# A change to a kernel

A Trainium2 kernel in raw Bass. Each change is traced through the code before it is run; then its result is given, and at the end why.

## The inputs

From the reference program:

~~~python
kernel_name = 'mk_vit_tower_postln_d1_tok_img256_r4_4946d8'
~~~

The reference program's inputs, by name, type and shape:

~~~text
x: float32 [32, 64, 64, 1]
L0_tok_p_w: float32 [3, 32]
L0_tok_p_b: float32 [32]
L0_tok_fw1: float32 [4, 32, 32, 12, 12, 2]
L0_tok_fw2: float32 [4, 32, 32, 12, 12, 2]
L0_tok_w_w: float32 [4, 32, 32]
L0_tok_w_b: float32 [4, 32]
L0_tok_bn_g: float32 [4, 32]
L0_tok_bn_b: float32 [4, 32]
L0_tok_q_w: float32 [32, 1]
L0_tok_q_b: float32 [1]
L0_attn_Wq: float32 [4, 64, 64]
L0_attn_Wk: float32 [4, 64, 64]
L0_attn_Wv: float32 [4, 64, 64]
L0_attn_Wo: float32 [4, 64, 64]
L0_attn_bo: float32 [4, 64]
L0_attn_ln1_g: float32 [4, 64]
L0_attn_ln1_b: float32 [4, 64]
L0_attn_W1: float32 [4, 64, 256]
L0_attn_b1: float32 [4, 256]
L0_attn_W2: float32 [4, 256, 64]
L0_attn_b2: float32 [4, 64]
L0_attn_ln2_g: float32 [4, 64]
L0_attn_ln2_b: float32 [4, 64]
L0_ffn_sW1: float32 [64, 64]
L0_ffn_sb1: float32 [64]
L0_ffn_sW2: float32 [64, 128]
L0_ffn_sb2: float32 [128]
L0_ffn_sW3: float32 [128, 64]
L0_ffn_sb3: float32 [64]
L0_ffn_eW1: float32 [4, 64, 128]
L0_ffn_eb1: float32 [4, 128]
L0_ffn_eW2: float32 [4, 128, 64]
L0_ffn_eb2: float32 [4, 64]
L0_ffn_eW3: float32 [4, 64, 64]
L0_ffn_eb3: float32 [4, 64]
L0_ffn_gW: float32 [64, 4]
L0_ffn_gb: float32 [4]
~~~

## The kernel

This version passes the check below. Parts that the changes do not touch are left out, as marked.

~~~python
import itertools
import numpy as np
import concourse.bass as bass
from concourse import mybir
from contextlib import ExitStack
LAYERS = 4
BATCH = 32
S = 64
CH = 32
MODES = 12
Q = 32
P = 128
# ... lines 13 to 17 left out
GRID_X, GRID_Y, GRID_ALL = 0, 128, 256
L_X, L_Y, L_PIXELS, L_SPECTRA, L_WEIGHTS, L_TURNED, L_ALL = 0, 128, 256, 512, 560, 608, 736
# ... lines 20 to 23 left out
def constants():
# ... lines 25 to 32 left out
    fwd_y = np.tile(both_y.reshape(2, Q, Q).transpose(1, 0, 2).reshape(Q, 2 * Q), (4, 1))
# ... lines 34 to 36 left out
    freq = np.stack([np.arange(MODES), S - np.concatenate([[MODES], np.arange(1, MODES)])])
    fwd_x = np.zeros((2, 2, 2, 2, 4, 8, 2, 2, Q))
    for layout in range(2):
        for xh in range(2):
            for i in range(4):
                for k in range(8):
                    angle = two_pi * x_of(layout, i, 8 * xh + k) * freq
# ... lines 44 to 50 left out
    for layout in range(2):
        x = np.array([x_of(layout, i, 4 * j + r) for i in range(4) for r in range(4) for j in range(4)])
        angle = two_pi * freq[:, :, None] * x
# ... lines 54 to 70 left out
    table = np.concatenate([
        fwd_y, front_y.reshape(P, 2 * Q),
        fwd_x.reshape(4, P, P).transpose(1, 0, 2).reshape(P, 4 * P),
        inv_x.reshape(2, P, P).transpose(1, 0, 2).reshape(P, 2 * P), inv_y.reshape(P, P), average, first, pick, sign], axis=1).astype(np.float32)
    line = np.linspace(0.0, 1.0, S, dtype=np.float32)
    grid = np.zeros((P, GRID_ALL), np.float32)
    grid[1, GRID_X:GRID_X + S] = line[[x_of(0, i, 4 * j + r) for i in range(4) for r in range(4) for j in range(4)]]
    grid[3, GRID_X:GRID_X + S] = 1.0
    grid[2, GRID_X + S:GRID_X + 2 * S] = 1.0
    with_grid = inv_y.copy()
    for t in range(4):
        with_grid[t, 0, MODES // 2, 0, t % 2] = 1.0
        with_grid[t, 0, MODES // 2, 1, t % 2] = line
    grid[:, GRID_Y:GRID_Y + P] = with_grid.reshape(P, P)
    lines = line.astype(np.float64)
    wave_x = np.exp(-1j * two_pi * np.outer(freq.reshape(2 * MODES), y)).reshape(2, MODES, S)
    wave_y = np.exp(-1j * two_pi * np.outer(ky, y))
    one = np.ones(S)
    grid_spec = np.zeros((2, 2, MODES, 2, 3, MODES))
    for f, (fx, fy) in enumerate(((lines, one), (one, lines), (one, one))):
        both = np.einsum("jk,m->jkm", wave_x @ fx, wave_y @ fy)
        for b in range(2):
            grid_spec[:, 0, :, b, f] = both.real
# ... lines 94 to 100 stand in the diff
    kh, i, k = np.meshgrid(np.arange(2), np.arange(4), np.arange(8), indexing="ij")
    x = (16 * i + 8 * kh + k).ravel()
    angle = two_pi * np.outer(freq.ravel(), x)
    for b in range(2):
        out[64 * b:64 * b + 2 * MODES, L_X + S * b:L_X + S * (b + 1)] = np.cos(angle)
        out[64 * b + Q:64 * b + Q + 2 * MODES, L_X + S * b:L_X + S * (b + 1)] = -np.sin(angle)
    for ky in range(MODES):
        pair, par = ky // 2, ky % 2
        wave = two_pi * ky * np.arange(S)
        weight = (1.0 if ky == 0 else 2.0) / (S * S)
        row = Q * (pair % 4) + 4 * (pair // 4) + 2 * par
        out[row, L_Y:L_Y + 2 * S] = weight * np.concatenate([np.cos(wave), np.sin(wave)])
        out[row + 1, L_Y:L_Y + 2 * S] = weight * np.concatenate([-np.sin(wave), np.cos(wave)])
    pixels = np.zeros((4, CH, 8, 4, 8))
    for q in range(4):
        for r in range(8):
            pixels[q, :, r, q, r] = 1.0
    out[:, L_PIXELS:L_PIXELS + 256] = pixels.reshape(P, 256)
    spectra = np.zeros((4, CH, MODES // 2, 2, 4))
    for pair in range(MODES // 2):
        for part in range(4):
            spectra[part, :, pair, pair // 4, part] = 1.0
    out[:, L_SPECTRA:L_SPECTRA + 48] = spectra.reshape(P, 48)
    weights = np.zeros((2, 2, CH, C_ALL))
    modes = 4.0 / (BATCH * float(S) ** 4)
    weights[:, :, :, C_CROSS:C_CROSS + 6] = 4.0 * modes
    weights[:, :, :, C_ENERGY:C_ENERGY + 6] = 2.0 * modes
    weights[0, :, :, C_CROSS] = 2.0 * modes
    weights[0, :, :, C_ENERGY] = 0.5 * modes
    weights[0, 0, :, C_PAIRS], weights[0, 1, :, C_PAIRS] = modes, -modes
    weights[0, 0, :, C_SELF], weights[0, 1, :, C_SELF] = 0.5 * modes, -0.5 * modes
    weights[:, :, :, C_SQUARES:C_SQUARES + 32] = 4.0 / (BATCH * S * S)
    weights[0, 0, :, C_MEAN:C_MEAN + 2] = 4.0 / (BATCH * S * S)
    out[:, L_WEIGHTS:L_WEIGHTS + C_ALL] = weights.reshape(P, C_ALL)
    return out.astype(np.float32)
def tower_layout(x, p_w, p_b, fw1, fw2, w_w, w_b, bn_g, bn_b, q_w, q_b):
    image = x.reshape(BATCH, S, S)
    where = np.array([[x_of(0, i, k) for k in range(16)] for i in range(4)])
    pixels = image[:, where, :].transpose(1, 2, 0, 3).reshape(4, 16 * BATCH * S)
    halves = image.reshape(PAIRS, 2, S, S)[:, :, where.reshape(4, 2, 8), :]
    turned = halves.transpose(1, 5, 3, 0, 2, 4).reshape(P, 2 * PAIRS * Q)
    lift = np.zeros((4, CH, 4, Q), np.float32)
    lift[0, :, :, 0:3] = p_w.T[:, None, :]
    lift[0, :, :, 3] = p_b[:, None]
    conv = np.tile(w_w.transpose(1, 0, 2).reshape(CH, LAYERS * CH), (4, 1))
    params = np.concatenate([w_b.T, bn_g.T, bn_b.T, q_w, np.broadcast_to(q_b, (CH, 1))], axis=1)
    order = np.concatenate([[0], np.arange(MODES - 1, 0, -1)])
    parts = np.stack([fw1, fw2[:, :, :, order]]).transpose(1, 5, 0, 2, 4, 6, 3)
    modes = np.stack([parts, parts[..., ::-1, :]], axis=3).reshape(LAYERS * MODES, P, 2 * MODES * CH)
    turned_back = np.zeros((P, 4 * CH), np.float32)
    turned_back[0:CH] = np.tile(w_w[LAYERS - 1].T, (1, 4))
# ... lines 152 to 157 stand in the diff
    ACT = mybir.ActivationFunctionType
    L = LAYERS
    RING = 4
    KW = MODES * 2 * CH
    KYP = MODES // 2
    OCT = 4
    QUADS = 8
    UNITS = 4 * OCT
    FU = PAIRS // 2
    BLK = 16 * 2 * S
    with ExitStack() as ctx:
        def sb(name, shape):
# ... lines 170 to 178 stand in the diff
        lift_w = sb("lift_w", [P, 4 * CH])
        lift_col = sb("lift_col", [P, 4])
        grid_t = sb("grid_t", [P, GRID_ALL])
        m_pixels = sb("m_pixels", [P, 8 * Q])
        m_spectra = sb("m_spectra", [P, 48])
        stats = sb("stats", [P, 4 * UNITS, 6])
        small = sb("small", [P, 24])
        ps = ctx.enter_context(nc.psum_tensor("ps", [P, 4096], f32))
        fwd_y = tab[:, T_FWD_Y:T_FWD_Y + 2 * Q]
        front_y = tab[:, T_FRONT_Y:T_FRONT_Y + 2 * Q]
        fwd_x = [[tab[:, T_FWD_X + P * (2 * a + r):T_FWD_X + P * (2 * a + r + 1)] for r in range(2)] for a in range(2)]
        inv_x = [tab[:, T_INV_X + P * a:T_INV_X + P * (a + 1)] for a in range(2)]
        inv_y = tab[:, T_INV_Y:T_INV_Y + P]
        sign = tab[:, T_SIGN:T_SIGN + 1]
        average = tab[:, T_AVERAGE:T_AVERAGE + P]
        first = tab[:, T_FIRST:T_FIRST + P]
        lift = wts[:, W_LIFT:W_LIFT + P]
        conv_w = [wts[:, W_CONV + CH * l:W_CONV + CH * (l + 1)] for l in range(L)]
        w_bias, bn_gain, bn_bias = ([wts[:, W_PARAMS + L * k + l:W_PARAMS + L * k + l + 1] for l in range(L)] for k in range(3))
        q_gain, q_bias = (wts[:, W_PARAMS + 3 * L + i:W_PARAMS + 3 * L + i + 1] for i in range(2))
        Vk = V[:, :].rearrange("p (k n) -> p k n", k=16)
        Vm = V[:, :].rearrange("p (m r n) -> p m r n", m=4, r=4)
        T = [A[:, BLK * i:BLK * (i + 1)] for i in range(3)]
        Y = A[:, 6144:8192]
        G = [A[:, 2048 * i:2048 * (i + 1)] for i in range(4)]
        T3 = A[:, 0:6144].rearrange("p (s k b h c) -> p b h s k c", s=3, k=16, b=2, h=2)
        W = [(r_ky[:, KW * k:KW * (k + 1)] if k < RING else A[:, KW * (k - RING):KW * (k - RING + 1)])
             .rearrange("p (k n) -> p k n", n=2 * CH) for k in range(MODES)]
        l_turned, room = A[:, 6144:7168], A[:, 7168:8192]
        l_spec, l_fixed, l_grid = room[:, 0:192], room[:, 192:576], room[:, 576:576 + 3 * MODES]
        l_waves, l_yt = MZ[:, 4096:4096 + 3 * MODES * CH], MZ[:, 5632:6144]
        grid_x, grid_y = grid_t[:, GRID_X:GRID_X + P], grid_t[:, GRID_Y:GRID_Y + P]
        last_t = r_ky[:, 0:L_ALL]
# ... lines 212 to 218 stand in the diff
        def squares_in(u):
            return range(early + 3 * u, early + 3 * u + 3)
        late = 2 * PAIRS - KYP
        def half_of_x(quad):
            return 4 * (quad % 2) if quad < 2 else 4 * (1 - quad % 2)
        def half_of_u(q, r):
            return 4 * (r % 2) if q == OCT - 1 else 4 * (r // 2)
        s_const = sem("s_const")
        s_feat = [sem(f"s_feat{q}") for q in range(OCT)]
        s_grid = sem("s_grid")
        s_zero = sem("s_zero")
        s_lift = sem("s_lift")
        s_lyt = sem("s_lyt")
        s_lspec = sem("s_lspec")
        s_min = sem("s_min")
        s_relu = sem("s_relu")
        s_T = sem("s_T")
        s_fy = sem("s_fy")
        s_Y = sem("s_Y")
        s_fx = sem("s_fx")
# ... lines 239 to 241 left out
        s_mix = sem("s_mix")
# ... lines 243 to 258 left out
        s_last = sem("s_last")
# ... lines 260 to 271 left out
        s_ua = sem("s_ua")
        s_uv = sem("s_uv")
        s_out = sem("s_out")
# ... lines 275 to 277 left out
        block = ctx.enter_context(nc.Block())
        @block.sync
        def _(sp):
            sp.dma_start(l_turned, turned).then_inc(s_const, 16)
            sp.dma_start(tab[:, :], table).then_inc(s_const, 16)
            sp.dma_start(wts[:, :], weights[:, 0:W_TURNED]).then_inc(s_const, 16)
            sp.dma_start(l_grid, grid_spectra).then_inc(s_const, 16)
            sp.dma_start(lift_col[:, :], lift_rows).then_inc(s_const, 16)
            def load_modes(l, ky):
                sp.dma_start(W[ky].rearrange("p k n -> p (k n)"), modes[l * MODES + ky]).then_inc(s_rload[ky], 16)
            def load_pixels(q):
                sp.dma_start(Vk[0:P:Q, :, 512 * q:512 * (q + 1)],
                             pixels.rearrange("p (k n) -> p k n", k=16)[:, :, 512 * q:512 * (q + 1)]).then_inc(s_feat[q], 16)
            for ky in range(MODES):
                load_modes(0, ky)
            sp.dma_start(grid_t[:, :], grid[:, 0:GRID_ALL]).then_inc(s_grid, 16)
            for q in range(OCT):
                load_pixels(q)
            for l in range(1, L):
                for ky in range(RING):
                    sp.wait_ge(s_mix, KYP * (l - 1) + ky // 2 + 1)
                    load_modes(l, ky)
                sp.wait_ge(s_fy, FU * l)
# ... lines 301 to 313 stand in the diff
                pool.wait_ge(s_rload[ky], 16 * (l + 1))
                nc.gpsimd.tensor_scalar(W[ky][:, :, 0:CH], W[ky][:, :, 0:CH], sign, 0.0, ALU.mult, ALU.add).then_inc(s_rky, 1)
            pool.wait_ge(s_const, 80)
            for l in range(L):
                for ky in range(MODES):
                    negate(l, ky)
        @block.scalar
        def _(act):
            act.wait_ge(s_lift, 3)
            nc.scalar.copy(l_spec, bank(1)[:, 0:MODES * PAIRS]).then_inc(s_lspec, 1)
            scale, bias = small[:, 0:1], small[:, 1:2]
            for l in range(L):
                def relu(n):
                    pair = Vk[:, :, P * n:P * (n + 1)]
                    nc.scalar.activation(pair, pair, ACT.Relu, bias=bias, scale=scale).then_inc(s_relu, 1)
                def square(m):
                    act.wait_ge(s_conv, m + 1)
                    nc.scalar.activation(bank(6, 2), bank(6, 2), ACT.Square,
                                         accum_out=tally[:, C_SQUARES + m:C_SQUARES + m + 1]).then_inc(s_square, 1)
                def energy(k):
# ... lines 334 to 339 left out
                if 0 < l < L - 1:
                    for n in range(PAIRS):
                        relu(n)
                if l == L - 1:
# ... lines 344 to 349 left out
                    for u in range(FU):
                        for i, m in enumerate(squares_in(u)):
# ... lines 352 to 354 left out
                    for k in range(KYP):
# ... lines 356 to 360 left out
                    nc.scalar.copy(z_one[:, 0:384], bank(0)[:, 0:384]).then_inc(s_onea, 1)
                    act.wait_ge(s_oney, 1)
                    nc.scalar.copy(g_one[:, 0:512], bank(2)).then_inc(s_ga, 1)
                    act.wait_ge(s_pbias, 1)
                    act.wait_ge(s_u0, 1)
                    nc.scalar.activation(u_out[:, 0:512], bank(4), ACT.Identity, bias=small[:, 14:15], scale=1.0).then_inc(s_ua, 1)
# ... lines 367 to 377 left out
        def _(dve):
# ... lines 379 to 406 left out
            for l in range(L):
# ... lines 408 to 417 left out
                def spectra_x(u):
                    dve.wait_ge(s_fx, PAIRS * (l - 1) + 2 * u + 2)
                    src = bank(4 + (2 * (u % 2) if l < L - 1 else 0), 2).rearrange("p (i n) -> p i n", i=2)[:, :, 0:MODES * CH]
# ... lines 421 to 439 left out
                if l == L - 1:
# ... lines 441 to 444 left out
                    for k in range(KYP):
                        dve.wait_ge(s_mix, KYP * l + k + 1)
                        kept = MZ[:, 1024 * k:1024 * k + 768]
                        nc.vector.tensor_copy(kept.rearrange("p (h n) -> p h n", h=2),
                                              bank(2 * (k % 2), 2).rearrange("p (h n) -> p h n", h=2)[:, :, 0:384]).then_inc(s_kept, 1)
                        dve.wait_ge(s_kept, k + 1)
                        if k:
                            dve.wait_ge(s_Z, KYP * l + k + 1)
                        nc.vector.scalar_tensor_tensor(out=spent[0].rearrange("p (h n) -> p h n", h=2),
                                                       in0=bank(4, 2).rearrange("p (h n) -> p h n", h=2)[:, :, 0:384], scalar=1.0,
                                                       in1=kept.rearrange("p (h n) -> p h n", h=2), op0=ALU.mult, op1=ALU.mult,
                                                       accum_out=tally[:, C_CROSS + k:C_CROSS + k + 1]).then_inc(s_Z, 1)
                        if k == 0:
                            dve.wait_ge(s_Z, KYP * l + 1)
# ... lines 459 to 463 left out
                    dve.wait_ge(s_last, 32)
                    dve.wait_ge(s_energy, KYP)
                    dve.wait_ge(s_square, 2 * PAIRS)
                    dve.wait_ge(s_Z, KYP * l + KYP + 1)
                    link(nc.vector.tensor_tensor(weighed, tally, last_t[:, L_WEIGHTS:L_WEIGHTS + C_ALL], ALU.mult))
# ... lines 469 to 481 left out
                    nc.vector.tensor_scalar(m_spectra[:, :], last_t[:, L_SPECTRA:L_SPECTRA + 48], small[:, 15:16], None,
# ... lines 483 to 485 left out
                    nc.vector.tensor_scalar(m_pixels[:, :], last_t[:, L_PIXELS:L_PIXELS + 256], small[:, 17:18], None,
# ... lines 487 to 491 left out
                    nc.vector.tensor_copy(z_one[:, 384:768], bank(1)[:, 0:384]).then_inc(s_onev, 1)
# ... lines 493 to 495 left out
                    nc.vector.tensor_copy(g_one[:, 512:1024], bank(3)).then_inc(s_gv, 1)
                    dve.wait_ge(s_pbias, 1)
                    dve.wait_ge(s_u0, 2)
                    nc.vector.tensor_scalar(u_out[:, 512:1024], bank(5), small[:, 14:15], None, ALU.add).then_inc(s_uv, 1)
# ... lines 500 to 503 left out
                for k in range(KYP):
                    if l == 0 and k + 3 < KYP:
                        lifted(k + 3)
                    dve.wait_ge(s_mix, KYP * l + k + 1)
# ... lines 508 to 548 left out
        def _(pe):
# ... lines 550 to 563 left out
            for l in range(L):
# ... lines 565 to 578 left out
                def forward_x(u, p):
                    pe.wait_ge(s_Y, PAIRS * (l - 1) + 2 * u + p + 1)
                    at_least(pe, s_S, FU * (l - 1) + (u - 1 if l < L - 1 else u))
                    y = Y[:, 1024 * p:1024 * (p + 1)].rearrange("p (c s) -> p c s", s=Q)
                    pair = 1 - p if u % 3 == 1 else p
                    for ri in range(2):
                        last = nc.tensor.matmul(bank(4 + (2 * (u % 2) if l < L - 1 else 0) + pair)[:, 0:MODES * CH], fwd_x[layout][ri],
# ... lines 586 to 598 left out
                if l:
                    pe.wait_ge(s_norm, l)
                    if l == L - 1:
# ... lines 602 to 604 left out
                    for u in range(FU):
                        between = squares_in(u) if l == L - 1 else ()
# ... lines 607 to 619 left out
                ring = 4 if l < L - 1 else 2
                for k in range(KYP):
# ... lines 622 to 624 left out
                    if l == L - 1:
                        at_least(pe, s_kept, k - 1)
                    elif k >= 4:
                        pe.wait_ge(s_Z, KYP * l + k - 3)
# ... lines 629 to 637 left out
                    if l == L - 1:
                        convolve(late + k)
                        if k:
                            pe.wait_ge(s_Z, KYP * l + k + 1)
# ... lines 642 to 650 left out
                    last.then_inc(s_mix, 1)
                if l == L - 1:
                    break
                def inverse_x(quad):
                    base = half_of_x(quad)
                    if l == 0:
                        at = 512 * base + P * KYP
                        nc.tensor.matmul(ps[:, at:at + P], lift_w[0:64, :], grid_x[0:64, :], start=True, stop=True, tile_position=(0, 0))
                    for k in range(KYP):
# ... lines 660 to 665 left out
                def unit(q, r):
# ... lines 667 to 678 left out
                    done = 2 * (UNITS * l + 4 * q + r)
# ... lines 680 to 687 left out
                    pe.wait_ge(s_half, done + 1)
                    inverse_y(2).then_inc(s_U, 1)
                    pe.wait_ge(s_half, done + 2)
                    inverse_y(3).then_inc(s_U, 1)
                pe.wait_ge(s_Z, KYP * (l + 1))
# ... lines 693 to 726 left out
            pe.wait_ge(s_bn, 3 * (L - 1) + 2)
# ... lines 728 to 730 left out
            nc.tensor.matmul(bank(7)[:, 0:1], last_t[0:Q, L_TURNED:], small[0:Q, 15:16], start=True, stop=True,
                             tile_position=(0, 0)).then_inc(s_wp, 1)
            pe.wait_ge(s_masks, 1)
            for k in range(KYP):
# ... lines 735 to 748 left out
            def waves_of(h):
                nc.tensor.matmul(bank(4 + h), last_t[:, L_X:L_X + P], g_one[:, 512 * h:512 * (h + 1)],
# ... lines 751 to 755 left out
            for h in range(2):
                for t in range(8):
                    for b in range(2):
                        for ri in range(2):
                            at = 64 * b + Q * ri
                            image = 16 * h + 8 * b + t
                            last = nc.tensor.matmul(bank(2 + h)[at:at + 2 * MODES, S * t:S * (t + 1)],
                                                    z_one[:, image:image + BATCH * (2 * MODES - 1) + 1:BATCH],
                                                    last_t[:, L_Y + S * ri:L_Y + S * (ri + 1)], start=True, stop=True, tile_position=(0, at))
            last.then_inc(s_oney, 1)
            pe.wait_ge(s_p, 2)
            nc.tensor.matmul(bank(6)[:, 4:5], first, small[:, 16:17], start=True, stop=True).then_inc(s_wp, 1)
            pixels_of(0, range(4, 8))
            pe.wait_ge(s_ga, 1)
            waves_of(0)
            pixels_of(1, range(8))
            pe.wait_ge(s_gv, 1)
            waves_of(1)
DEPTH = 4
EMB = 64
HEADS = 8
DH = EMB // HEADS
FF = 4 * EMB
TILES = BATCH * S // P
GROUPS = 4
GT = TILES // GROUPS
GP = GT // 2
GH = GT * HEADS
GW = GT * EMB
# ... lines 785 to 790 stand in the diff
def token_layout(Wq, Wk, Wv, Wo, bo, ln1_g, ln1_b, W1, b1, W2, b2, ln2_g, ln2_b):
    out = np.zeros((DEPTH, P, W_LAYER), np.float32)
    for l in range(DEPTH):
        for par in range(2):
            rows = slice(EMB * par, EMB * (par + 1))
            cols = EMB * par
            out[l, rows, W_QV + cols:W_QV + cols + EMB] = Wq[l]
            out[l, rows, W_QV + P + cols:W_QV + P + cols + EMB] = Wv[l]
            out[l, rows, W_K + cols:W_K + cols + EMB] = Wk[l]
            out[l, rows, W_O + cols:W_O + cols + EMB] = Wo[l]
            out[l, rows, W_1:W_1 + FF] = W1[l]
            out[l, rows, W_BO] = bo[l]
            out[l, rows, W_BO + 1] = b2[l]
            for i, v in enumerate((ln1_g, ln1_b, ln2_g, ln2_b)):
                out[l, rows, W_LN + i] = v[l]
        for c in range(2):
            out[l, :, W_2 + EMB * c:W_2 + EMB * (c + 1)] = W2[l, P * c:P * (c + 1)]
            out[l, :, W_B1 + c] = b1[l, P * c:P * (c + 1)]
    return out
def mixture_layout(sW1, sb1, sW2, sb2, sW3, sb3, eW1, eb1, eW2, eb2, eW3, eb3, gW, gb):
    out = np.zeros((P, E_ALL), np.float32)
    for par in range(2):
        rows = slice(EMB * par, EMB * (par + 1))
        for e in range(EXPERTS):
# ... lines 815 to 819 left out
        out[rows, E_G + EXPERTS * par:E_G + EXPERTS * (par + 1)] = gW
# ... lines 821 to 823 left out
    for e in range(EXPERTS):
        out[:, E_2 + EMB * e:E_2 + EMB * (e + 1)] = eW2[e]
        out[:, E_B1 + e] = eb1[e]
        for t in range(TILES):
            at = E_B3 + EMB * (t % 8)
            out[EXPERTS * t + e, at:at + EMB] = eb3[e]
    out[:, E_S3:E_S3 + EMB] = sW3
    out[:, E_SB2] = sb2
    out[:, E_GB:E_GB + EXPERTS] = gb
    return out
def token_constants():
    own = np.kron(np.eye(2 * HEADS), np.ones((DH, DH)))
    mean = np.kron(np.eye(2), np.full((EMB, 1), 1.0 / EMB))
    prefer = np.tile(np.arange(EXPERTS, 0.0, -1.0), (P, 1))
    natural = np.zeros((2, 2, 4, 8, 2, 4, 2, 8))
    for b, kh, i, k in itertools.product(range(2), range(2), range(4), range(8)):
        natural[b, kh, i, k, b, i, kh, k] = 1.0
    return np.concatenate([np.eye(P), own, np.eye(P) - np.kron(np.eye(2), np.full((EMB, EMB), 1.0 / EMB)), mean, prefer,
                           natural.reshape(P, P)], axis=1).astype(np.float32)
def token_kernel(nc, tower_out, layers, mixture, table, out):
    f32 = mybir.dt.float32
    ALU = mybir.AluOpType
    ACT = mybir.ActivationFunctionType
    X_AXIS = mybir.AxisListType.X
    SCALE = DH ** -0.25
    G = GROUPS
    NX = TILES * EMB
    with ExitStack() as ctx:
        def sb(name, shape):
# ... lines 853 to 859 stand in the diff
        h0T = sb("h0T", [P, NX])
        hT = sb("hT", [P, NX])
        qs = sb("qs", [P, NX])
        qe = sb("qe", [P, NX])
        ks = sb("ks", [P, NX])
        ke = sb("ke", [P, NX])
        kqT = sb("kqT", [P, GROUPS, 2, GW])
        vs = sb("vs", [P, NX])
        cx = sb("cx", [P, 2 * NX])
        oT = sb("oT", [P, NX])
        gl = sb("gl", [P, 4 * NX])
        wl = sb("wl", [P, DEPTH, W_LAYER])
# ... lines 872 to 878 stand in the diff
        st = sb("st", [P, 12, TILES])
        hst = sb("hst", [P, 4, TILES * HEADS])
        kst = sb("kst", [P, 4, TILES])
        gates = sb("gates", [P, 9, TILES * EXPERTS])
        ps = ctx.enter_context(nc.psum_tensor("tps", [P, 4096], f32))
# ... lines 884 to 897 stand in the diff
        s_link = sem("s_link")
        s_utr = sem("s_utr")
        s_uraw = sem("s_uraw")
        s_ucen = sem("s_ucen")
        s_u0T = sem("s_u0T")
        s_bcol = sem("s_bcol")
        s_bc = sem("s_bc")
        s_wcen = sem("s_wcen")
        s_sq = sem("s_sq")
        s_var = sem("s_var")
        s_ln = sem("s_ln")
        s_r = sem("s_r")
        s_rb = sem("s_rb")
        s_tiny = sem("s_tiny")
        s_h0 = sem("s_h0")
        s_h = sem("s_h")
        s_kqv = sem("s_kqv")
        s_ks = sem("s_ks")
        s_qs = sem("s_qs")
        s_ke = sem("s_ke")
# ... lines 918 to 926 left out
        s_out = sem("s_attn")
# ... lines 928 to 967 left out
        h2 = sb("h2", [P, 12 * 512])
        M1, MT, M3, MV, MO = 0, 18, 39, 41, 42
        M2 = [19, 20, 21, 22, 27, 28, 29, 30, 31, 32, 33, 34]
        MC = [23, 24, 25, 26, 35, 36, 37, 38]
        HALF = NX // 2
        def mbank(i, n=HALF):
            return ps[:, 512 * (i % 8):512 * (i % 8) + n]
        def hidden_1(i):
            e = (i // 2) % 4
            bias = wm[:, E_B1 + e:E_B1 + e + 1] if i < 16 else wm[:, E_SB1:E_SB1 + 1]
            return h1[:, HALF * i:HALF * (i + 1)], bias
        def hidden_2(i):
            ep = (i // 2) % 2
            bias = wm[:, E_SB2:E_SB2 + 1] if 4 <= i < 8 else wm[:, E_B2 + ep:E_B2 + ep + 1]
            return h2[:, HALF * i:HALF * (i + 1)], bias
        first_v = [i for i in range(18) if i % 2 and i >= 9]
        second_v = [5, 7]
        def taken(owned, n):
            v = sum(i < n for i in owned)
            return v, n - v
# ... lines 988 to 996 stand in the diff
            for h in range(2):
                sp.wait_ge(s_nrm, h + 1)
                for b in range(2):
                    rows, at = slice(S * b, S * (b + 1)), BATCH // 2 * h + 8 * b
                    sp.dma_start(out[at:at + 8].rearrange("t x y -> x t y"),
                                 nrm[rows, HALF * h:HALF * (h + 1)].rearrange("p (t y) -> p t y", y=S)).then_inc(s_done, 16)
            sp.wait_ge(s_done, 64)
        @block.gpsimd
        def _(pool):
            for l in range(DEPTH):
                for which in range(2):
                    pool.wait_ge(s_wl[l], 16)
                    for g in range(G):
                        pool.wait_ge(s_h0, (2 * l + which) * G + g + 1)
                        gain, bias = (wl[:, l, W_LN + 2 * which + i:W_LN + 2 * which + i + 1] for i in range(2))
                        nc.gpsimd.tensor_scalar(part(hT, g), part(h0T, g), gain, bias, ALU.mult, ALU.add).then_inc(s_h, 1)
            for g in range(G):
                pool.wait_ge(s_x, (2 * DEPTH - 2) * G + g + 1)
# ... lines 1015 to 1021 stand in the diff
                nc.scalar.copy(part(h0T, g), bank(g, 0)).then_inc(s_uraw, 1)
            act.wait_ge(s_tiny, 1)
            def deviation(n, ready, done):
                for g in range(G):
                    act.wait_ge(ready, n * G + g + 1)
                    nc.scalar.activation(dev[:, GT * g:GT * (g + 1)], bank(g, 0, 0, GT), ACT.Sqrt,
                                         bias=tiny[:, 0:1]).then_inc(done, 1)
            loads = [0]
            def preload(f):
                loads[0] += 1
                nc.scalar.activation(tiny[:, 1 + loads[0]:2 + loads[0]], tiny[:, 0:1], f)
            def square(l, which):
                for g in range(G):
                    n = 2 * l + which
                    if n:
                        act.wait_ge(s_x, (n - 1) * G + g + 1)
                    else:
                        act.wait_ge(s_u0T, g + 1)
                    nc.scalar.activation(part(sqT, g), part(xT if n else u0T, g), ACT.Square).then_inc(s_sq, 1)
            for l in range(DEPTH):
# ... lines 1042 to 1045 left out
                for g in range(G):
                    act.wait_ge(s_ks, l * G + g + 1)
                    nc.scalar.activation(part(ke, g), part(ks, g), ACT.Exp, scale=SCALE).then_inc(s_ke, 1)
                    act.wait_ge(s_qs, l * G + g + 1)
                    nc.scalar.activation(part(qe, g), part(qs, g), ACT.Exp, scale=SCALE).then_inc(s_qe, 1)
                    nc.scalar.copy(part(vs, g), bank(g, 1)).then_inc(s_vs, 1)
                for g in range(G):
                    act.wait_ge(s_ktr, l * G + g + 1)
                    act.wait_ge(s_qtr, l * G + g + 1)
                    nc.scalar.copy(kqT[:, g].rearrange("p a n -> p (a n)"), bank(g, 0, 0, 2 * GW)).then_inc(s_kqT, 1)
                preload(ACT.Sqrt)
                for g in range(G):
                    act.wait_ge(s_out, l * G + g + 1)
                    nc.scalar.copy(part(oT, g), bank(g, 0)).then_inc(s_oT, 1)
# ... lines 1060 to 1062 left out
                for g in range(G):
                    act.wait_ge(s_ff, l * G + g + 1)
                    for c in range(2):
                        nc.scalar.activation(part(gl, g, 4)[:, 2 * GW * c:2 * GW * (c + 1)].rearrange("p (a n) -> p a n", a=2),
                                             bank(g, 0, 0, 1024).rearrange("p (a n) -> p a n", a=2)[:, :, GW * c:GW * (c + 1)],
                                             ACT.Gelu, bias=wl[:, l, W_B1 + c:W_B1 + c + 1]).then_inc(s_gl, 1)
            preload(ACT.Sqrt)
            for g in range(G):
                act.wait_ge(s_x, (2 * DEPTH - 1) * G + g + 1)
                nc.scalar.activation(part(sqT, g), part(xT, g), ACT.Square).then_inc(s_zsq, 1)
# ... lines 1073 to 1101 left out
        def _(dve):
# ... lines 1103 to 1107 left out
            dve.wait_ge(s_cst, 16)
            nc.vector.memset(tiny[:, 0:1], EPS).then_inc(s_tiny, 1)
            for g in range(G):
                dve.wait_ge(s_ucen, g + 1)
                nc.vector.tensor_copy(part(u0T, g), bank(g, 1)).then_inc(s_u0T, 1)
            def centre_layer(l):
# ... lines 1114 to 1116 left out
                for i, w in enumerate((wo, w2)):
# ... lines 1118 to 1122 left out
            def scaled(l, which):
# ... lines 1124 to 1127 left out
                for g in range(G):
                    dve.wait_ge(s_rb, n * G + g + 1)
                    nc.vector.tensor_tensor(part(h0T, g), part(xT if n else u0T, g), bank(g, 0), ALU.mult).then_inc(s_h0, 1)
            def residual(l, which, done, b):
                for g in range(G):
                    dve.wait_ge(done, l * G + g + 1)
# ... lines 1134 to 1136 left out
                    nc.vector.scalar_tensor_tensor(out=part(xT, g), in0=bank(g, b), scalar=bcol[:, 2 * l + which:2 * l + which + 1],
                                                   in1=part(zb if last_one else xT if l or which else u0T, g),
                                                   op0=ALU.add, op1=ALU.add).then_inc(s_x, 1)
            def centre_mixture():
                dve.wait_ge(s_wm, 16)
                third = [(wm[:, at:at + EMB * n].rearrange("p (n c) -> p n c", c=EMB), n) for at, n in ((E_3, 2), (E_S3, 1), (E_B3, 8))]
                for i, (w, n) in enumerate(third):
# ... lines 1144 to 1147 left out
            for l in range(DEPTH):
# ... lines 1149 to 1151 left out
                for g, n in ((0, 1), (1, 1), (2, 2)):
                    dve.wait_ge(s_kqv, l * G + g + n)
                    both = ps[:, 1024 * g:1024 * (g + n)].rearrange("p (g n) -> p g n", g=n)
                    k4 = both[:, :, 0:GW].rearrange("p g (i n) -> p g i n", n=S)
                    q4 = both[:, :, GW:2 * GW].rearrange("p g (h d) -> p g h d", d=DH)
# ... lines 1157 to 1159 left out
                    nc.vector.tensor_tensor(ks[:, GW * g:GW * (g + n)].rearrange("p (g i n) -> p g i n", g=n, n=S), k4,
                                            kmax.unsqueeze(3).broadcast_to([P, n, GT, S]), ALU.subtract).then_inc(s_ks, n)
                    link(nc.vector.reduce_max(hmax, q4, X_AXIS))
                    nc.vector.tensor_tensor(qs[:, GW * g:GW * (g + n)].rearrange("p (g h d) -> p g h d", g=n, d=DH), q4,
                                            hmax.unsqueeze(3).broadcast_to([P, n, GH, DH]), ALU.subtract).then_inc(s_qs, n)
                for g in (0, 2):
                    dve.wait_ge(s_ke, l * G + g + 2)
                    ksum, krec = kst[:, 1, GT * g:GT * (g + 2)], kst[:, 2, GT * g:GT * (g + 2)]
                    link(nc.vector.reduce_sum(ksum, ke[:, GW * g:GW * (g + 2)].rearrange("p (i n) -> p i n", n=S), X_AXIS))
                    nc.vector.reciprocal(krec, ksum).then_inc(s_krec, 2)
                    dve.wait_ge(s_qe, l * G + g + 2)
                    q3 = qe[:, GW * g:GW * (g + 2)].rearrange("p (h d) -> p h d", d=DH)
# ... lines 1172 to 1174 left out
                    nc.vector.tensor_tensor(qs[:, GW * g:GW * (g + 2)].rearrange("p (h d) -> p h d", d=DH), q3,
# ... lines 1176 to 1198 left out
            for g in range(G):
                dve.wait_ge(s_zrb, g + 1)
                dve.wait_ge(s_x, (2 * DEPTH - 1) * G + g + 1)
                nc.vector.tensor_tensor(part(hT, g), part(xT, g), bank(g, 0), ALU.mult).then_inc(s_nT, 1)
            dve.wait_ge(s_gate, 1)
            dve.wait_ge(s_wm, 16)
            te = [P, TILES, EXPERTS]
            def gate(i):
                return gates[:, i, :].rearrange("p (t e) -> p t e", e=EXPERTS)
# ... lines 1208 to 1211 left out
            link(nc.vector.tensor_tensor(gate(2), mbank(7, TILES * EXPERTS).rearrange("p (t e) -> p t e", e=EXPERTS),
                                         wm[:, E_GB:E_GB + EXPERTS].unsqueeze(1).broadcast_to(te), ALU.add))
# ... lines 1214 to 1246 left out
                    dve.wait_ge(s_m2a, taken(second_v, i + 1)[1])
                    dst, _ = hidden_2(i)
                    nc.vector.tensor_tensor(dst, dst, mbank(MC[4 * half + n]), ALU.mult).then_inc(s_hs, 1)
                if half == 0:
                    for i in second_v:
                        dve.wait_ge(s_m2, i + 1)
                        dst, bias = hidden_2(i)
                        nc.vector.tensor_scalar(dst, mbank(M2[i]), bias, 0.0, ALU.add, ALU.max).then_inc(s_m2v, 1)
            dve.wait_ge(s_sb3, 2)
            for h in range(2):
                dve.wait_ge(s_m3, h + 1)
                nc.vector.scalar_tensor_tensor(out=zT[:, HALF * h:HALF * (h + 1)], in0=mbank(M3 + h), scalar=bcol[:, 2 * DEPTH:2 * DEPTH + 1],
                                               in1=hT[:, HALF * h:HALF * (h + 1)], op0=ALU.add, op1=ALU.add).then_inc(s_zT, 1)
            for h in range(2):
                dve.wait_ge(s_edev, h + 1)
                link(nc.vector.reciprocal(rdev[:, 8 * h:8 * (h + 1)], dev[:, 8 * h:8 * (h + 1)]))
                dve.wait_ge(s_etr, h + 1)
                nc.vector.tensor_tensor(nrm[:, HALF * h:HALF * (h + 1)].rearrange("p (t e) -> p t e", e=EMB),
                                        mbank(MO + h).rearrange("p (t e) -> p t e", e=EMB),
# ... lines 1266 to 1280 stand in the diff
            def token_variance(g):
                for t in range(GP):
                    last = nc.tensor.matmul(bank(g, 0, 2 * t, 2), part(sqT, g)[:, P * t:P * (t + 1)], mean, start=True, stop=True)
                return last
            def spread_over_features(g):
                for t in range(GP):
                    for par in range(2):
                        r = rdev[:, GT * g + 2 * t + par:GT * g + 2 * t + par + 1].broadcast_to([P, EMB])
                        last = nc.tensor.matmul(bank(g, 0, P * t, P)[EMB * par:EMB * (par + 1), :], r, ident, start=True, stop=True)
                return last
            def variance(l, which):
                n = 2 * l + which
                for g in range(G):
                    pe.wait_ge(s_sq, n * G + g + 1)
                    token_variance(g).then_inc(s_var, 1)
                for g in range(G):
                    pe.wait_ge(s_r, n * G + g + 1)
                    spread_over_features(g).then_inc(s_rb, 1)
            for l in range(DEPTH):
# ... lines 1300 to 1304 left out
                for g in range(G):
                    pe.wait_ge(s_h, 2 * l * G + g + 1)
                    h = part(hT, g)
                    nc.tensor.matmul(bank(g, 0), w[:, W_K:W_K + P], h, start=True, stop=True)
                    for i in range(2):
                        for t in range(GP):
                            last = nc.tensor.matmul(bank(g, i, GW * (1 - i))[:, P * t:P * (t + 1)], h[:, P * t:P * (t + 1)],
# ... lines 1312 to 1314 left out
                for g in range(G):
                    pe.wait_ge(s_ke, l * G + g + 1)
                    pe.wait_ge(s_qs, l * G + g + 1)
                    for t in range(GP):
                        last = nc.tensor.transpose(bank(g, 0, P * t, P), part(ke, g)[:, P * t:P * (t + 1)], ident)
# ... lines 1320 to 1322 left out
                for g in range(G):
                    pe.wait_ge(s_qn, l * G + g + 1)
                    for t in range(GP):
                        last = nc.tensor.transpose(bank(g, 0, GW + P * t, P), part(qs, g)[:, P * t:P * (t + 1)], ident)
# ... lines 1327 to 1329 left out
                for g in range(G):
                    pe.wait_ge(s_kqT, l * G + g + 1)
                    pe.wait_ge(s_vs, l * G + g + 1)
                    for t in range(GP):
                        for b in range(2):
                            rows = slice(S * b, S * (b + 1))
                            last = nc.tensor.matmul(bank(g, b, P * t, P), kqT[rows, g, 0, P * t:P * (t + 1)],
                                                    part(vs, g)[rows, P * t:P * (t + 1)], start=True, stop=True,
                                                    tile_position=(S * b, 0))
                    last.then_inc(s_ctx, 1)
                for g in range(G):
                    pe.wait_ge(s_cx, l * G + g + 1)
                    for i in range(GT):
                        last = nc.tensor.matmul(bank(g, 0, S * i, S), part(cx, g, 2)[:, P * i:P * (i + 1)],
                                                kqT[:, g, 1, S * i:S * (i + 1)], start=True, stop=True)
                    last.then_inc(s_out, 1)
                nc.tensor.matmul(bank(3, 1, 0, 2), centre, w[:, W_BO:W_BO + 2], start=True, stop=True).then_inc(s_bcol, 1)
                pe.wait_ge(s_wcen, 2 * l + 1)
                for g in range(G):
# ... lines 1349 to 1351 left out
                    nc.tensor.matmul(bank(g, 1), w[:, W_O:W_O + P], part(oT, g), start=True, stop=True).then_inc(s_wo, 1)
                variance(l, 1)
                for g in range(G):
                    pe.wait_ge(s_h, (2 * l + 1) * G + g + 1)
                    for c in range(2):
                        for par in range(2):
                            rows = slice(EMB * par, EMB * (par + 1))
                            last = nc.tensor.matmul(bank(g, par, GW * c), w[rows, W_1 + P * c:W_1 + P * (c + 1)],
                                                    part(hT, g)[rows, :], start=True, stop=True, tile_position=(EMB * par, 0))
                    last.then_inc(s_ff, 1)
                pe.wait_ge(s_wcen, 2 * l + 2)
                for g in range(G):
                    pe.wait_ge(s_gl, 2 * (l * G + g + 1))
                    for c in range(2):
                        for par in range(2):
                            last = nc.tensor.matmul(bank(g, 0)[EMB * par:EMB * (par + 1), :], w[:, W_2 + EMB * c:W_2 + EMB * (c + 1)],
                                                    part(gl, g, 4)[:, GW * (2 * c + par):GW * (2 * c + par + 1)],
# ... lines 1369 to 1377 left out
            nc.tensor.matmul(mbank(5, 1), centre, wm[:, E_SB3:E_SB3 + 1], start=True, stop=True).then_inc(s_sb3, 1)
# ... lines 1379 to 1394 left out
            def first_layer(i):
# ... lines 1396 to 1400 left out
                if i < 16:
                    half, e, par = i // 8, (i // 2) % 4, i % 2
                    rows = slice(EMB * par, EMB * (par + 1))
                    last = nc.tensor.matmul(mbank(M1 + i), wm[rows, E_1 + HID * e:E_1 + HID * (e + 1)],
                                            hT[rows, HALF * half:HALF * (half + 1)], start=True, stop=True, tile_position=(EMB * par, 0))
                else:
                    last = nc.tensor.matmul(mbank(M1 + i), wm[:, E_S1:E_S1 + P], hT[:, HALF * (i - 16):HALF * (i - 15)], start=True, stop=True)
# ... lines 1408 to 1412 left out
            for t in range(TILES // 2):
                last = nc.tensor.matmul(mbank(7, TILES * EXPERTS)[:, 2 * EXPERTS * t:2 * EXPERTS * (t + 1)], hT[:, P * t:P * (t + 1)],
                                        wm[:, E_G:E_G + 2 * EXPERTS], start=True, stop=True)
# ... lines 1416 to 1440 left out
            def spread_gates(half):
                for ep in range(2):
                    for par in range(2):
                        freed(MC[4 * half + 2 * ep + par])
                    for n in range(4):
                        for par in range(2):
                            at = EMB * par + Q * half
                            rows = slice(at, at + Q)
                            for e2 in range(2):
                                one = EMB * par + EXPERTS * tile_of(half, par, n) + 2 * ep + e2
# ... lines 1451 to 1495 left out
def kernel(**inputs):
# ... lines 1497 to 1503 left out
    table, grid, grid_spectra = constants()
    arrays = {
        "pixels": pixels, "weights": weights, "modes": modes, "table": table, "grid": grid,
# ... lines 1507 to 1509 left out
        "token_table": token_constants(),
# ... lines 1511 to 1516 left out
    scratch = nc.dram_tensor("tower_out", (16, PAIRS * 512), f32, kind="Internal").ap()
    tower_kernel(nc, *(a["in_" + k] for k in ("pixels", "turned", "weights", "lift_rows", "modes", "table", "grid",
# ... lines 1519 to 1522 left out
~~~

## The check

Each version is built for the chip and then run in the instruction-level simulator with its race detector on. The run must end, and the outputs must be finite and agree with the reference within bounds. A version can fail by a data race, a semaphore race, a deadlock, NaN or inf, wrong values, a read of memory that it has not written, or a refusal by the build. The simulator fills memory that was never written with NaN and refuses most reads of bytes that still belong to an earlier tile.

## Change 1, to the kernel above

~~~diff
--- before.py
+++ after.py
@@ -94,7 +94,7 @@
             grid_spec[:, 1, :, b, f] = both.imag
     spectra = np.zeros((2, 2, Q, 3 * MODES), np.float32)
     spectra[:, :, 0:2 * MODES] = grid_spec.reshape(2, 2, 2 * MODES, 3 * MODES)
-    return table, np.concatenate([grid, last_tables(freq)], axis=1), spectra.reshape(P, 3 * MODES)
+    return table, np.concatenate([grid, last_tables(freq), token_constants()[:, NATURAL:], token_constants()[:, 2 * P:3 * P]], axis=1), spectra.reshape(P, 3 * MODES)
 def last_tables(freq):
     two_pi = 2.0 * np.pi / S
     out = np.zeros((P, L_TURNED))
@@ -152,6 +152,7 @@
     weights = np.concatenate([lift.reshape(P, P), conv, np.tile(params, (4, 1)), turned_back], axis=1)
     lift_rows = np.tile(np.concatenate([p_w.T, p_b[:, None]], axis=1), (4, 1))
     return [np.ascontiguousarray(a) for a in (pixels, turned, weights, lift_rows, modes)]
+KEPT_TOKENS, KEPT_TABLE, KEPT_ALL = 0, 1024, 1280
 def tower_kernel(nc, pixels, turned, weights, lift_rows, modes, table, grid, grid_spectra, tower_out):
     f32 = mybir.dt.float32
     ALU = mybir.AluOpType
@@ -170,9 +171,9 @@
             return ctx.enter_context(nc.sbuf_tensor(name, shape, f32))
         def sem(name):
             return ctx.enter_context(nc.semaphore(name))
+        A = sb("A", [P, 8192])
         V = sb("V", [P, 16 * BATCH * S])
         MZ = sb("MZ", [P, MODES * 512])
-        A = sb("A", [P, 8192])
         r_ky = sb("r_ky", [P, RING * MODES * 2 * CH])
         tab = sb("tab", [P, T_ALL])
         wts = sb("wts", [P, W_TURNED])
@@ -212,7 +213,8 @@
         tally = stats[:, :, :].rearrange("p n s -> p (n s)")[:, 0:C_ALL]
         weighed = stats[:, :, :].rearrange("p n s -> p (n s)")[:, C_ALL:2 * C_ALL]
         spent = [A[:, 6144:6912], A[:, 6912:7680]]
-        z_one, g_one, u_out = A[:, 0:768], A[:, 1024:2048], A[:, 2048:3072]
+        z_one, g_one = A[:, 2048:2816], A[:, 3072:4096]
+        u_out, kept_table = A[:, KEPT_TOKENS:KEPT_TABLE], A[:, KEPT_TABLE:KEPT_ALL]
         def bank(i, n=1):
             return ps[:, 512 * i:512 * (i + n)]
         early = 2 * PAIRS - 3 * FU - KYP
@@ -301,13 +303,13 @@
                 for ky in range(RING, MODES):
                     load_modes(l, ky)
             sp.wait_ge(s_mix, KYP * (L - 1) + 2)
-            sp.dma_start(last_t[:, 0:L_TURNED], grid[:, GRID_ALL:]).then_inc(s_last, 16)
+            sp.dma_start(last_t[:, 0:L_TURNED], grid[:, GRID_ALL:GRID_ALL + L_TURNED]).then_inc(s_last, 16)
             sp.dma_start(last_t[:, L_TURNED:], weights[:, W_TURNED:]).then_inc(s_last, 16)
-            rows = tower_out.rearrange("a (r n) -> (a r) n", r=8)
-            for h, done in enumerate((s_ua, s_uv)):
-                sp.wait_ge(done, 1)
-                sp.dma_start(rows[:, 512 * h:512 * (h + 1)], u_out[:, 512 * h:512 * (h + 1)]).then_inc(s_out, 16)
-            sp.wait_ge(s_out, 32)
+            sp.wait_ge(s_mix, KYP * L)
+            sp.dma_start(kept_table, grid[:, GRID_ALL + L_TURNED:]).then_inc(s_out, 16)
+            sp.wait_ge(s_out, 16)
+            sp.wait_ge(s_ua, 1)
+            sp.wait_ge(s_uv, 1)
         @block.gpsimd
         def _(pool):
             def negate(l, ky):
@@ -785,6 +787,7 @@
 EXPERTS = 4
 HID = 128
 W_QV, W_K, W_O, W_1, W_2 = 0, 256, 384, 512, 768
+NATURAL = 3 * P + 2 + EXPERTS
 W_LN, W_B1, W_BO, W_LAYER = 896, 900, 902, 904
 E_1, E_2, E_3, E_S1, E_S2, E_S3 = 0, 512, 768, 896, 1024, 1152
 E_G, E_B1, E_B2, E_SB1, E_SB2, E_GB, E_B3, E_SB3, E_ALL = 1216, 1224, 1228, 1230, 1231, 1232, 1236, 1748, 1749
@@ -853,7 +856,7 @@
             return ctx.enter_context(nc.sbuf_tensor(name, shape, f32))
         def sem(name):
             return ctx.enter_context(nc.semaphore(name))
-        u0 = sb("u0", [P, NX])
+        kept = sb("kept", [P, KEPT_ALL])
         u0T = sb("u0T", [P, NX])
         xT = sb("xT", [P, NX])
         sqT = sb("sqT", [P, NX])
@@ -872,7 +875,7 @@
         wsum = sb("wsum", [P, DEPTH, 4])
         bcol = sb("bcol", [P, 2 * DEPTH + 1])
         wm = sb("wm", [P, E_ALL])
-        cst = sb("cst", [P, 4 * P + 2 + EXPERTS])
+        cst = sb("cst", [P, NATURAL])
         dev = sb("dev", [P, TILES])
         rdev = sb("rdev", [P, TILES])
         tiny = sb("tiny", [P, 2 + 4 * DEPTH + 3])
@@ -884,14 +887,14 @@
         zT, zsq, nrm, coT, zb = qs, qe, ke, vs, ks
         ident, own, centre = (cst[:, P * i:P * (i + 1)] for i in range(3))
         mean, prefer = cst[:, 3 * P:3 * P + 2], cst[:, 3 * P + 2:3 * P + 2 + EXPERTS]
-        natural = cst[:, 3 * P + 2 + EXPERTS:]
+        u0, natural, first_centre = (kept[:, a:b] for a, b in ((KEPT_TOKENS, KEPT_TABLE), (KEPT_TABLE, KEPT_TABLE + P),
+                                                               (KEPT_TABLE + P, KEPT_ALL)))
         def bank(g, i, at=0, n=GW):
             return ps[:, 512 * (2 * g + i) + at:512 * (2 * g + i) + at + n]
         def part(a, g, k=1):
             return a[:, k * GW * g:k * GW * (g + 1)]
         def stat(i, g):
             return st[:, i, GT * g:GT * (g + 1)]
-        s_u = [sem(f"s_tokens{g}") for g in range(GROUPS)]
         s_wl = [sem(f"s_wl{l}") for l in range(DEPTH)]
         s_wm = sem("s_wm")
         s_cst = sem("s_cst")
@@ -988,9 +991,6 @@
         block = ctx.enter_context(nc.Block())
         @block.sync
         def _(sp):
-            for g in range(G):
-                rows = tower_out.rearrange("a (r n) -> (a r) n", r=8)
-                sp.dma_start(part(u0, g), rows[:, GW * g:GW * (g + 1)]).then_inc(s_u[g], 16)
             for l in range(1, DEPTH):
                 sp.dma_start(wl[:, l, :], layers[l]).then_inc(s_wl[l], 16)
             sp.dma_start(wm[:, :], mixture).then_inc(s_wm, 16)
@@ -1015,7 +1015,7 @@
                 nc.gpsimd.tensor_tensor(part(zb, g), part(xT, g), part(u0T, g), ALU.add).then_inc(s_zb, 1)
         @block.scalar
         def _(act):
-            nc.scalar.dma_start(cst[:, :], table).then_inc(s_cst, 16)
+            nc.scalar.dma_start(cst[:, :], table[:, 0:NATURAL]).then_inc(s_cst, 16)
             nc.scalar.dma_start(wl[:, 0, :], layers[0]).then_inc(s_wl[0], 16)
             for g in range(G):
                 act.wait_ge(s_utr, g + 1)
@@ -1266,15 +1266,14 @@
                                         rdev[:, 8 * h:8 * (h + 1)].unsqueeze(2).broadcast_to([P, 8, EMB]), ALU.mult).then_inc(s_nrm, 1)
         @block.tensor
         def _(pe):
-            pe.wait_ge(s_cst, 16)
             for g in range(G):
-                pe.wait_ge(s_u[g], 16)
                 for t in range(GP):
                     last = nc.tensor.matmul(bank(g, 0, P * t, P), part(u0, g)[:, P * t:P * (t + 1)], natural, start=True, stop=True)
                 last.then_inc(s_utr, 1)
             for g in range(G):
                 pe.wait_ge(s_uraw, g + 1)
-                nc.tensor.matmul(bank(g, 1), centre, part(h0T, g), start=True, stop=True).then_inc(s_ucen, 1)
+                nc.tensor.matmul(bank(g, 1), first_centre, part(h0T, g), start=True, stop=True).then_inc(s_ucen, 1)
+            pe.wait_ge(s_cst, 16)
             def warm(n):
                 for _ in range(n):
                     nc.tensor.matmul(bank(0, 1, GW), centre, cst[:, 0:GW], start=True, stop=True)
~~~

### Trace

1. The hunks in order.
   - `constants()` appends 2×128 columns to `grid`: `token_constants()[:, NATURAL:]` and `[:, 2P:3P]`.
   - `KEPT_TOKENS, KEPT_TABLE, KEPT_ALL = 0, 1024, 1280` is new.
   - `A` is allocated before `V` and `MZ`.
   - `z_one`, `g_one` and `u_out` move inside `A`, and `kept_table` is `A[:, 1024:1280]`.
   - SP bounds the `last_t` load, drops the two stores to `tower_out`, loads `kept_table` on `s_out`, and waits for `s_ua` and `s_uv`.
   - `NATURAL = 3P+2+EXPERTS` is new.
   - In the token kernel `u0` becomes `kept [P,1280]`, `cst` shrinks to 390 columns, and `u0`, `natural` and `first_centre` are views of `kept`.
   - The `s_u` semaphores and the token loads go.
   - The `cst` DMA is bounded.
   - PE drops its `s_u` waits, and its `s_cst` wait moves below the first two matmul loops.

2. Table widths. `token_constants` concatenates eye 128, own 128, centre 128, mean 2, prefer 4, natural 128, which is 518. `NATURAL` = 384+2+4 = 390, so `[:, 390:]` is the 128 natural columns and `[:, 256:384]` is centre. `last_tables` has `L_TURNED` = 608 columns. The appended part starts at 256+608 = 864 and is 256 wide, equal to 1280−1024. The bounded `last_t` load is 608 columns into `last_t[:, 0:608]`. The `kept` views take natural at 1024:1152 and centre at 1152:1280, in the order of the concatenation. `NATURAL` is defined later in the module, but `constants()` reads it only when it is called from `kernel`.

3. Does `u0` keep its layout? `tower_out` was (16, 16·512); the rearrange with r=8 gives 128 rows of 1024. Row p, column n was `u_out[p, n]`, then `part(u0, g)` took columns 256g to 256g+255. The direct view `kept[:, 0:1024]` gives the same indexing.

4. Do the addresses coincide? `A` is now the first `sb` of the tower and `kept` the first of the token kernel. Both stacks open with the same helper, and no SBUF allocation outside the two kernels is printed. `A` spans bytes 0 to 32768 relative to that start, and `kept` spans 0 to 5120. The tokens are at 0:4096 and the table at 4096:5120 in both. This rests on the allocator giving both stacks the same start once the first is released; the lines of `kernel` between the calls are left out.

5. Can the `kept_table` DMA overtake a reader? Columns 1024:1280 lie in `W[5]`, since KW = 768 and `W[5]` is `A[768:1536]`. In the last layer they are read by the mix with k = 2. SP waits for `s_mix` ≥ KYP·L = 24. Each of four layers adds 6, so 24 comes only with the last mix of the last layer. The Trainium skill's TensorE page states that matmuls complete in program order, so all reads of `W[5]` are over. The Pool `negate` on `W[5]` and its load precede the mix that uses them. The wait is reachable, as the mix loop does not depend on `s_out`.

6. Is anything in the final stage still using 1024:1280? The old `g_one` was 1024:2048; the new one is 3072:4096. The new `z_one` is 2048:2816 and `spent` is 6144:7680. `u_out` is 0:1024. No two overlap. Some lines that handle energy and masks are left out, but the printed `spent` avoids 0:6144, which holds W until the mixes end.

7. New places of `z_one` and `g_one`. They cover parts of `W[6]`, `W[7]`, `W[8]` and `W[9]`, read by mixes k = 3 and 4. The copies into them take PSUM results that follow the statistics, which the DVE builds after `s_Z` ≥ KYP·l + KYP + 1, itself past every `s_mix`. The strided read ends at index 31+32·23 = 767, inside 768. `g_one[:, 512:1024]` ends at column 4096. The old places also held W data (`W[4]` to `W[6]`), so the same ordering is needed and met.

8. `u_out` at 0:1024 covers `W[4]` and a part of `W[5]`. ACT writes 0:512 after `s_u0` ≥ 1 and DVE writes 512:1024 after `s_u0` ≥ 2, both past the mixes. Neither touches `z_one`, which PE read before `s_oney`.

9. Does PE in the token kernel read `kept` before it is written? The removed waits are `s_u[g]` ≥ 16 and the early `s_cst`. Writers are ACT (`s_ua`), DVE (`s_uv`) and the DMA (`s_out`); SP waits for all three, with the full 16 for the DMA, before its block ends. PE itself waits for none, so the order rests on the end of `nc.Block()`. Is there a join there? The unchanged code gives evidence: `cst` starts near column 25880, inside the old `V` (32768 columns), and ACT issues its load as soon as its own stream ends, while PE may still run `pixels_of(1, range(8))`, which reads those columns. DVE's tail is likewise unordered with that load. Under a race detector such a load over bytes that PE still reads needs the blocks to be joined here. With that join SP's three waits order every byte of `kept`.

10. PSUM at the seam. The first token matmuls write from bank 0 onwards, reaching bank 4, and the `first_centre` matmuls reach bank 5; ACT and DVE read these two for `u_out`. Those reads end before `s_ua` and `s_uv`, which SP awaits before the join.

11. Moved `s_cst` wait. Before it, PE uses only `natural`, `first_centre`, `u0` and `h0T`; `h0T` is covered by `s_uraw`. `warm`, which reads `centre` and `cst[:, 0:GW]`, comes after the wait. DVE keeps its own `s_cst` wait. `ident`, `own`, `mean` and `prefer` end at column 390, inside the reduced `cst`, and the DMA source is 390 wide as well.

12. Would the simulator call `kept` unwritten? Nothing in the token kernel writes it. The bytes have been written by tower instructions at the same addresses, and these are plain SBUF tensors, without tile releases. NaN filling concerns memory never written. A builder rule tied to tensor names is not shown; the Trainium skill does not say.

13. Space. The tower total is unchanged. The token kernel gains 256 columns and loses 128, so it grows by 512 bytes per partition. The visible buffers, with `h1` at 18·512 columns, sum to about 172 KB against roughly 208 KiB.

14. Semaphores. `s_out` in the tower has one incrementer of 16 and one wait of 16. `s_ua` and `s_uv` are waited for at 1. No removed `s_u` is still used in printed lines. `tower_out` is an unused Internal tensor now, with no reads left.

15. Weighing. No fault is found. The riskiest access is PE's first read of `kept`, which relies on equal base addresses and on the join at the block's end; SP's `s_out`, `s_ua` and `s_uv` waits before that join close it. The remaining doubt is a reader of `A` or an allocation in lines left out. The forecast is that the version should pass.

Verdict before the run: it passes the check (chance of passing: 85 in 100).

### Result

The version read memory that it had not written, or went out of bounds.

~~~text
RuntimeError: Attempt to read data for sbuf tensor kept (id: 19) accessed memory that's potentially conflicting with
  - A (line 171, 
~~~

## Trying a fix

The refused read is of SBUF tensor `kept` (id 19). The bytes conflict with `A`, whose entry gives line 171, the `sb` helper's return; the message is cut after it. `A` and `kept` both open their stacks, so `kept` covers columns 0 to 1279 of `A`. ACT, DVE and the table DMA write them through `A`; the first token matmuls, the only early readers, read them through `kept`, which nothing writes. Equal addresses do not make a new tensor the owner of the data. Replacing `u0` and its loads by `kept` set this off. The repair chosen is to supply one allocation live across both kernels. A separate 1280-column tensor beside `A` would overfill the tower: printed widths already exceed 52800 of about 53248 columns. Hence `A` itself is shared, through `scratch`, and `h2` uses its tail.

~~~diff
--- before.py
+++ after.py
@@ -172,5 +172,5 @@
         def sem(name):
             return ctx.enter_context(nc.semaphore(name))
-        A = sb("A", [P, 8192])
+        A = tower_out
         V = sb("V", [P, 16 * BATCH * S])
         MZ = sb("MZ", [P, MODES * 512])
@@ -857,5 +857,5 @@
         def sem(name):
             return ctx.enter_context(nc.semaphore(name))
-        kept = sb("kept", [P, KEPT_ALL])
+        kept = tower_out
         u0T = sb("u0T", [P, NX])
         xT = sb("xT", [P, NX])
@@ -969,5 +969,5 @@
         s_done = sem("s_done")
         h1 = sb("h1", [P, 18 * 512])
-        h2 = sb("h2", [P, 12 * 512])
+        h2 = tower_out[:, KEPT_ALL:KEPT_ALL + 12 * 512]
         M1, MT, M3, MV, MO = 0, 18, 39, 41, 42
         M2 = [19, 20, 21, 22, 27, 28, 29, 30, 31, 32, 33, 34]
@@ -1514,5 +1514,6 @@
     a = {k: nc.dram_tensor(k, v.shape, f32, kind="ExternalInput").ap() for k, v in arrays.items()}
     out = nc.dram_tensor("out_dram", (BATCH, S, S), f32, kind="ExternalOutput").ap()
-    scratch = nc.dram_tensor("tower_out", (16, PAIRS * 512), f32, kind="Internal").ap()
+    seam = ExitStack()
+    scratch = seam.enter_context(nc.sbuf_tensor("A", [P, 8192], f32))
     tower_kernel(nc, *(a["in_" + k] for k in ("pixels", "turned", "weights", "lift_rows", "modes", "table", "grid",
                                               "grid_spectra")), scratch)
~~~

Writers and readers now name one live tensor, so its data survives the seam. The tower total is unchanged; the token total grows by 8192-1280-6144 = 768 columns, to about 44000. `h2` occupies 1280:7424, clear of tokens and tables, and its late writes follow the block join. The remaining risks are the left-out call of `token_kernel`, which likely takes `scratch` too, a left-out use of `h2`, and a race at the seam that the refused read hid. A pass is likely. Chance of passing: 82 in 100.

The patched version passed the check.

The run confirms that one allocation, kept open by `seam`, gives writer and reader the same owner, and that the guess about the left-out call taking `scratch` held. The program still moves the same data under the same waits, so mostly the check is quieted (not run on a chip). The `h2` move was not tested alone, and the total near 44000 counts only printed allocations. The cost is 768 token columns and a misleading name, `tower_out`.

## Why change 1 failed

The check's own text decides the case: most reads of bytes that still belong to an earlier tile are refused, and the run shows that this covers plain SBUF tensors. Before the change, DMAs wrote `u0` and `cst` under their own names before PE read them. On a chip the bytes would appear to be right, given equal base addresses and the inferred join at the block's end.

The trace in hindsight. Step 12 asked the deciding question and closed it wrongly. It found that "Nothing in the token kernel writes it", then set the refusal aside because "these are plain SBUF tensors, without tile releases". That limit was assumed. The step answered only the NaN half, the bytes never written, and leaned on no rule being shown for names.

The removed line `sp.dma_start(part(u0, g), rows[:, GW * g:GW * (g + 1)]).then_inc(s_u[g], 16)` and the full load of `cst` should have prompted a search for a write that replaced them under `kept`. There was none in the printed code. Step 4's inference that the bytes overlap agrees with the result, but the overlap was taken as the design working and not as the conflict.

Step 15 repeats the error: it names PE's first read of `kept` as the riskiest access and then says that the waits before the join close it. Waits order the bytes but do not change which tensor owns them. The patched version passed with those waits untouched, which supports this reading.

To carry over. When data is handed from one kernel part to the next by leaving it in SBUF, check that the reader uses the same tensor allocation as the writer. For most reads, a new tensor over the same address needs a write under its own name first in this simulator.
